# A change to a kernel

A Trainium2 kernel in raw Bass. Each change is traced through the code before it is run; then its result is given, and at the end why.

## The inputs

The reference program's inputs, by name, type and shape:

~~~text
x: float32 [32, 256, 256]
ctx_1024: float32 [32, 120, 256]
mask_S2_ik0: int32 [120]
L0_attn_Wq: float32 [256, 256]
L0_attn_bq: float32 [256]
L0_attn_Wk: float32 [256, 256]
L0_attn_bk: float32 [256]
L0_attn_Wv: float32 [256, 256]
L0_attn_bv: float32 [256]
L0_attn_Wo: float32 [256, 256]
L0_attn_bo: float32 [256]
L0_attn_Wq_lsr: float32 [16, 16, 32]
L0_attn_Wk_lsr: float32 [16, 16, 32]
L0_xattn_qkv_w: float32 [768, 256]
L0_xattn_proj_w: float32 [256, 256]
L0_xattn_proj_b: float32 [256]
L0_ffn_W_r: float32 [256, 256]
L0_ffn_W_k: float32 [256, 256]
L0_ffn_W_v: float32 [256, 256]
L0_ffn_mu_r: float32 [256]
L0_ffn_mu_k: float32 [256]
~~~

## The kernel

This version passes the check below. Parts that the changes do not touch are left out, as marked.

~~~python
from contextlib import ExitStack
import concourse.bass as bass
from concourse import mybir
F32 = mybir.dt.float32
F32R = mybir.dt.float32r
BF16 = mybir.dt.bfloat16
I32 = mybir.dt.int32
ALU = mybir.AluOpType
ACT = mybir.ActivationFunctionType
AX_X = mybir.AxisListType.X
P = 128
RING = 3
HEADS, DH, RANK = 16, 16, 32
EPS = 1e-5
MASKED = -1e30
XATTN_HEADS = 8
IN, SCORES, PROBS, CROSS, FFN = range(5)
LAST_SKEW = FFN
ONES_ROW = 48
STACK_ROWS = ONES_ROW + 2
VW = 32
class Batch:
    def __init__(self, at, skew):
        self.n = at - skew
        self.slot = self.n % RING
        self.turn = self.n // RING
    def chunks_done(self, order, c):
        return len(order) * self.n + order.index(c) + 1
    def dma_count(self, dmas):
        return (self.turn + 1) * (16 * dmas)
def decoder_layer(nc, x, x_turned, ctx_turned, mask_in, Wq, bq, WkT, bk, WvT, bv, WoT, bo, Wq_lsr_turned, Wk_lsr_turned,
                  Wxq, Wxk, WxvT, WpT, proj_b, WrT, WkfT, WvfT, mu_r, mu_k, out):
    B, T, C = x.shape
    M = ctx_turned.shape[2]
    NT, KC = T // P, C // P
    XSCALE = float(C // XATTN_HEADS) ** -0.5
    assert NT == 2 and KC == 2 and M <= P and C == HEADS * DH
    es = ExitStack()
    with es:
        def sb(name, shape, dt=F32):
            return es.enter_context(nc.sbuf_tensor(name, shape, dt))
        def ps(name, shape, dt=F32):
            return es.enter_context(nc.psum_tensor(name, shape, dt))
        def sem(name):
            return es.enter_context(nc.semaphore(name))
# ... lines 46 to 57 left out
        SPLIT = ("Wk", "Wv", "Wo", "Wr", "Wkf", "Wvf")
# ... lines 59 to 63 left out
        BQ, BK, BV, MUR, MUK = range(5)
# ... lines 65 to 69 left out
        x_in = sb("x_in", [P, KC, T])
        xT = [[sb(f"xT_{part}{r}", [P, KC, T], F32R) for part in ("hi", "lo")] for r in range(RING)]
        parts = [sb(f"parts{s}", [P, KC, 2, T], F32R) for s in range(2)]
        stack = [[sb(f"stack{s}_{r}", [P, HEADS // 2, T], F32R) for r in range(RING)] for s in range(2)]
# ... lines 74 to 124 left out
        x3 = sum3
        parts_dram = [[nc.dram_tensor(f"parts_dram{s}_{r}", [KC * P, 2, T], F32, kind="Internal").ap()
# ... lines 127 to 132 left out
        def sems(*names):
            return {n: sem(n) for n in names}
        filled = sems(*["f_" + n for n in ("q", "k", "v", "mT", "yT", "z1", "x1T", "s2", "g", "z2",
                                           "kx", "vx", "x2T", "k3", "r3", "v3", "yu")])
        s_filled, t_filled = sem("s_filled"), sem("t_filled")
        o_filled = [sem(f"o_filled{c}") for c in range(2)]
        exp_done = [sem(f"exp_done{c}") for c in range(6)]
        a_ = sems("xT_hi", "q_hi", "k_hi", "v_ready", "yT_hi", "x1T_ready", "a_exp_done", "g_ready",
                  "vx_ready", "x2T_ready", "k_relu_done", "r_tanh_done", "k_act_ready", "xk_hi", "xr_hi", "k_act_hi",
                  "kxT_ready",
                  "x1_ready", "x2_ready")
        x3_ready = [sem(f"x3_ready{j}") for j in range(NT)]
        max_done = [sem(f"max_done{c}") for c in range(6)]
        yu_ready = [sem(f"yu_ready{c}") for c in range(2)]
        v_ = sems("xT_lo", "yT_lo", "q_lo", "k_lo", "o_inverse", "y_ready", "shift_done", "shift_hi", "shift_lo",
                  "s2_max_done", "s2_neg_done", "s2_rec_done", "a_ready", "sum1_done", "sum2_done", "sum3_done",
                  "gated_done", "xr_ready", "xk_ready", "xk_lo", "k_act_lo")
# ... lines 150 to 155 left out
        offset_done = [sem(f"offset_done{i}") for i in range(3)]
        x_loaded = sem("x_loaded")
        parts_saved = [[sem(f"parts_saved{s}_{r}") for r in range(RING)] for s in range(2)]
        stack_loaded = [sem(f"stack_loaded{r}") for r in range(RING)]
        shift_loaded = [sem(f"shift_loaded{r}") for r in range(RING)]
        ctx_loaded = [sem(f"ctx_loaded{r}") for r in range(2)]
        x_res_loaded = sem("x_res_loaded")
        out_saved = sem("out_saved")
        loaded_first, loaded_rest = sem("loaded_first"), sem("loaded_rest")
        weight_names = raw_names + ["Wxv", "Wp"]
        weight_loaded = {n: (loaded_first, 16 * 2) if i < 2 else (loaded_rest, 16 * (len(weight_names) - 2))
                         for i, n in enumerate(weight_names)}
        lsr_loaded = sem("lsr_loaded")
        bias_loaded = sem("bias_loaded")
        small_loaded = sem("small_loaded")
        consts_ready = sem("consts_ready")
        consts_step = sem("consts_step")
        dve_consts = sem("dve_consts")
        ident_ready = sem("ident_ready")
        block_diag_ready = sem("block_diag_ready")
        v_zeroed = sem("v_zeroed")
        w_split = sem("w_split")
        w_ready = sem("w_ready")
        setup_filled = sem("setup_filled")
        setup_taken = sem("setup_taken")
        def wait(eng, s, count):
            if count > 0:
                eng.wait_ge(s, count)
        BANK_USERS = [
            [("q", IN, v_["q_lo"]), ("x2T", FFN, a_["x2T_ready"]),
             ("x1T", CROSS, a_["x1T_ready"]), ("s2", CROSS, a_["a_exp_done"]), ("r3", FFN, a_["r_tanh_done"]),
             ("mT", SCORES, v_["shift_done"]), ("z2", CROSS, v_["sum2_done"]), ("vx", PROBS, a_["vx_ready"])],
            [("yT", CROSS, v_["yT_lo"]), ("z1", CROSS, v_["sum1_done"]), ("k", IN, v_["k_lo"]),
             ("v", SCORES, a_["v_ready"]), ("k3", FFN, a_["k_relu_done"]), ("g", CROSS, a_["g_ready"]),
             ("v3", FFN, v_["gated_done"]), ("kx", PROBS, a_["kxT_ready"])],
        ]
        WHERE = {u[0]: (bank, i) for bank in range(2) for i, u in enumerate(BANK_USERS[bank])}
        def bank_of(what):
            return ps_m[WHERE[what][0]]
        def bank_free(pe, what, at):
            bank, i = WHERE[what]
            users = BANK_USERS[bank]
            for back in range(1, 3 * len(users)):
                j = (i - back) % len(users)
                _, skew, read = users[j]
                at_j = at + (i - back - j) // len(users)
                if live(at_j, skew):
                    pe.wait_ge(read, Batch(at_j, skew).n + 1)
                    break
            return ps_m[bank]
        NARROW = (0, 1)
        S_ORDER = [0, 2, 3, 1, 4, 5]
        T_ORDER = [0, 2, 3, 1, 4, 5]
        def chunk_heads(c):
            return range(8 * c, 8 * c + 8) if c in NARROW else range(4 * (c - 2), 4 * (c - 2) + 4)
        def column(c, h):
            width = P if c in NARROW else T
            return 512 * (h % 2) + width * ((h - chunk_heads(c)[0]) // 2)
        def before(order, c, b):
            i = order.index(c)
            return (order[i - 1], b.n + 1) if i else (order[-1], b.n)
        block = es.enter_context(nc.Block())
        def flat(t):
            return t[:].rearrange("p a b -> p (a b)")
        def live(at, skew):
            return 0 <= Batch(at, skew).n < B
        def run_steps(step, ahead=0, between=None):
            for t in range(B + LAST_SKEW + ahead):
                step(t)
                if t == 0 and between:
                    between()
        @block.sync
        def _(sp):
            for i, v in enumerate((Wq_lsr_turned, Wk_lsr_turned)):
                sp.dma_start(lsrT[:, i], v.rearrange("r (a h) d -> r a (h d)", a=KC)).then_inc(lsr_loaded, 16)
            def load_weight(n):
                dst = raw[n] if n in raw else wT[n][:]
                sp.dma_start(dst, weight_dram[n].rearrange("(a p) c -> p a c", p=P)).then_inc(weight_loaded[n][0], 16)
            def load_column(i, v, loaded):
                with nc.allow_non_contiguous_dma(reason="256 values to a column"):
                    sp.dma_start(cols[:, i, :], v.rearrange("(a p) -> p a", p=P)).then_inc(loaded, 16)
            for n in weight_names[:2]:
                load_weight(n)
            sp.dma_start(x_in[:], x_turned[0, :, :].rearrange("(k p) t -> p k t", p=P)).then_inc(x_loaded, 16)
            load_column(BQ, bq, bias_loaded)
            load_column(BK, bk, bias_loaded)
            for n in weight_names[2:]:
                load_weight(n)
            for i, v in ((BV, bv), (MUR, mu_r), (MUK, mu_k)):
                load_column(i, v, small_loaded)
            for i, v in enumerate((bo, proj_b)):
                sp.dma_start(rows[:, i, :], v.rearrange("(o c) -> o c", o=1)).then_inc(small_loaded, 16)
            sp.dma_start(mask_i[:], mask_in.rearrange("(m o) -> m o", o=1)).then_inc(small_loaded, 16)
            def tokens(ap, n):
                return ap[n, :, :]
            def load_x(b):
                wait(sp, v_["xT_lo"], b.n)
                sp.dma_start(x_in[:], tokens(x_turned, b.n).rearrange("(k p) t -> p k t", p=P)).then_inc(x_loaded, 16)
            def step(at):
                if live(at, IN) and at > 0:
                    load_x(Batch(at, IN))
                at = at - 1
                b = Batch(at, IN)
                if live(at, PROBS):
                    c = Batch(at, PROBS)
                    wait(sp, v_["sum1_done"], c.n)
                    sp.dma_start(x_res[:], tokens(x, c.n).rearrange("(j p) c -> p j c", p=P)).then_inc(x_res_loaded, 16)
                if live(at, IN):
                    if b.n == 0:
                        sp.wait_ge(consts_ready, 1)
                    if b.n >= RING:
                        before_it = Batch(at - 3, IN)
                        sp.wait_ge(t_filled, before_it.chunks_done(T_ORDER, T_ORDER[-1]))
                    for s, ready, which in ((0, "q_lo", (0, 0, 1)), (1, "k_lo", (0, 1, 0))):
                        sp.wait_ge(v_[ready], b.n + 1)
                        sp.dma_start(parts_dram[s][b.slot].rearrange("(a p) w t -> p a w t", p=P), parts[s][:].bitcast(F32)) \
                            .then_inc(parts_saved[s][b.slot], 16)
                        sp.wait_ge(parts_saved[s][b.slot], b.dma_count(1))
                        for g in range(2):
                            for row, part in enumerate(which):
                                src = parts_dram[s][b.slot].rearrange("(j g d) w t -> g w d j t", g=2, d=DH)[g, part]
                                r0 = 64 * g + DH * row
                                sp.dma_start(stack[s][b.slot][r0:r0 + DH].bitcast(F32), src) \
                                    .then_inc(stack_loaded[b.slot], 16)
                if live(at, SCORES):
                    c = Batch(at, SCORES)
                    wait(sp, filled["f_vx"], c.n - 1)
                    sp.dma_start(ctxT[c.n % 2][:], tokens(ctx_turned, c.n).rearrange("(k p) m -> p k m", p=P)) \
                        .then_inc(ctx_loaded[c.n % 2], 16)
                if live(at, SCORES):
                    c = Batch(at, SCORES)
                    sp.wait_ge(v_["shift_lo"], c.n + 1)
                    for g in range(2):
                        for part in range(2):
                            r0 = 64 * g + ONES_ROW + part
                            sp.dma_start(stack[0][c.slot][r0:r0 + 1].bitcast(F32),
                                         shift_parts[8 * g:8 * g + 8, part, :].bitcast(F32)).then_inc(shift_loaded[c.slot], 16)
                if live(at, FFN):
                    c = Batch(at, FFN)
                    for j in range(NT):
                        sp.wait_ge(x3_ready[j], c.n + 1)
                        sp.dma_start(tokens(out, c.n)[j * P:(j + 1) * P, :], x3[:, j, :]).then_inc(out_saved, 16)
            run_steps(step, ahead=1)
            sp.wait_ge(out_saved, 16 * NT * B)
        @block.tensor
        def _(pe):
            bank_no = [0]
            def setup_bank():
                n = bank_no[0]
                bank_no[0] += 1
                return setup_banks[n]
            pe.wait_ge(lsr_loaded, 32)
            bank = setup_bank()
            for a in range(KC):
                last = nc.tensor.matmul(bank[:, a * P:(a + 1) * P], lsrT[:, 0, a, :], lsrT[:, 1, a, :],
                                        start=True, stop=True)
            last.then_inc(setup_filled, 1)
# ... lines 313 to 327 left out
            def other_weights():
# ... lines 329 to 336 left out
                pe.wait_ge(dve_consts, 1)
                pe.wait_ge(consts_ready, 1)
                pe.wait_ge(w_ready, len(SPLIT))
                for a in range(KC):
# ... lines 341 to 347 left out
                pe.wait_ge(setup_taken, SETUP_TOTAL)
            def turn_tiles(bank, src):
                for k in range(KC):
                    for j in range(NT):
                        last = nc.tensor.transpose(bank[:, k * T + j * P:k * T + (j + 1) * P],
                                                   src[:, j, k * P:(k + 1) * P], ident[:])
                return last
            def rows_out(bank, w, src):
                n = src.shape[-1]
                for a in range(KC):
                    for k in range(KC):
                        last = nc.tensor.matmul(bank[:, a * n:(a + 1) * n], w[:, k, a * P:(a + 1) * P], src[:, k, :],
                                                start=(k == 0), stop=(k == KC - 1))
                return last
            def tokens_out(bank, src, w, tiles=NT, rows=P):
                for j in range(tiles):
                    for k in range(KC):
                        last = nc.tensor.matmul(bank[0:rows, j * C:(j + 1) * C], src[:, k, j * P:j * P + rows], w[:, k, :],
                                                start=(k == 0), stop=(k == KC - 1))
                return last
            def split_terms(w, src):
                return [(w_hi[w], src[0]), (w_hi[w], src[1]), (w_lo[w], src[0])]
            def rows_out_split(bank, w, src):
                for a in range(KC):
                    terms = [(ww[:, k, a * P:(a + 1) * P], ss[:, k, :]) for k in range(KC) for ww, ss in split_terms(w, src)]
                    for e, (ww, ss) in enumerate(terms):
                        last = nc.tensor.matmul(bank[:, a * T:(a + 1) * T], ww, ss, start=(e == 0),
                                                stop=(e == len(terms) - 1))
                return last
            def tokens_out_split(bank, src, w):
                for j in range(NT):
                    terms = [(ss[:, k, j * P:(j + 1) * P], ww[:, k, :]) for k in range(KC) for ww, ss in split_terms(w, src)]
                    for e, (ss, ww) in enumerate(terms):
                        last = nc.tensor.matmul(bank[:, j * C:(j + 1) * C], ss, ww, start=(e == 0),
                                                stop=(e == len(terms) - 1))
                return last
            def scores(b, c, target, free, free_count, done, left, right, mask):
                wait(pe, free, free_count)
                heads = chunk_heads(c)
                rows_at = 0 if (c in NARROW) == (left is stack[0]) else P
                width, col = (P, rows_at) if c in NARROW else (T, 0)
                for h in heads:
                    r0 = 64 * (h % 2)
                    at_h = column(c, h)
                    o = target[:, at_h:at_h + width]
                    first_in_bank = h - heads[0] < 2
                    rows_n = STACK_ROWS if left is stack[1] else ONES_ROW
                    nc.tensor.matmul(o, left[b.slot][r0:r0 + rows_n, h // 2, rows_at:rows_at + P],
                                     right[b.slot][r0:r0 + rows_n, h // 2, col:col + width],
                                     start=first_in_bank, stop=False, skip_group_check=True)
                for half in range(2):
                    o = target[:, half * 512:(half + 1) * 512]
                    if c in NARROW:
                        last = nc.tensor.matmul(o, identb[:], mask[:].rearrange("p a b -> p (a b)"),
                                                start=False, stop=True, skip_group_check=True)
                    else:
                        o = o.rearrange("p (n w) -> p n w", n=2)
                        o = o[:, :, P:2 * P] if left is stack[0] else o[:, :, 0:P]
                        last = nc.tensor.matmul(o, identb[:], mask[:, 0:2, :], start=False, stop=True,
                                                skip_group_check=True)
                last.then_inc(done, 1)
            def step(at):
                A, Sb, Pb, X, F = (Batch(at, s) for s in range(5))
                on = [live(at, s) for s in range(5)]
                def S(c):
                    if on[SCORES]:
                        if c == S_ORDER[0]:
                            pe.wait_ge(stack_loaded[Sb.slot], Sb.dma_count(12))
                        prev, count = before(S_ORDER, c, Sb)
                        scores(Sb, c, ps_s, max_done[prev], count, s_filled, stack[0], stack[1], mask_s)
                def Tr(c):
                    if on[PROBS]:
                        if c == T_ORDER[0]:
                            pe.wait_ge(shift_loaded[Pb.slot], Pb.dma_count(4))
                        prev, count = before(T_ORDER, c, Pb)
                        scores(Pb, c, ps_t, exp_done[prev], count, t_filled, stack[1], stack[0], mask_t)
                def PV(half):
                    if not on[PROBS]:
                        return
                    b = Pb
                    wait(pe, v_["y_ready"], b.n)
                    if half == 0:
# ... lines 430 to 432 left out
                    for g in (2 * half, 2 * half + 1):
                        at_g = T * (g % 2)
                        for tile in range(NT):
                            for j in range(4):
# ... lines 437 to 440 left out
                                last = nc.tensor.matmul(ps_o[VW * j:VW * (j + 1), half, at_g + T - width:at_g + T],
                                                        v_pad[b.slot][:, tile, h, :], p[c][:, at_h:at_h + width],
                                                        start=(tile == 0 and g == 2 * half), stop=(tile == 1),
                                                        skip_group_check=True)
                    last.then_inc(o_filled[half], 1)
# ... lines 446 to 459 left out
                if on[IN]:
                    bank = bank_free(pe, "q", at)
                    pe.wait_ge(v_["xT_lo"], A.n + 1)
                    rows_out_split(bank, "Wq", xT[A.slot]).then_inc(filled["f_q"], 1)
                Tr(2)
                if on[CROSS]:
# ... lines 466 to 474 left out
                if on[IN]:
                    bank = bank_free(pe, "k", at)
                    rows_out_split(bank, "Wk", xT[A.slot]).then_inc(filled["f_k"], 1)
                S(1)
                Tr(1)
# ... lines 480 to 483 left out
                if on[SCORES]:
                    bank = bank_free(pe, "v", at)
                    pe.wait_ge(v_["xT_lo"], Sb.n + 1)
                    tokens_out_split(bank, xT[Sb.slot], "Wv").then_inc(filled["f_v"], 1)
                S(4)
                Tr(4)
# ... lines 490 to 508 left out
                if on[CROSS]:
# ... lines 510 to 514 left out
                    last.then_inc(filled["f_g"], 1)
                if on[SCORES]:
                    bank = bank_free(pe, "mT", at)
                    pe.wait_ge(max_done[5], Sb.n + 1)
                    for i in range(NT):
                        last = nc.tensor.transpose(bank[0:HEADS, i * P:(i + 1) * P],
# ... lines 521 to 527 left out
                if on[CROSS]:
# ... lines 529 to 531 left out
                    for j in range(NT):
                        last = nc.tensor.matmul(bank[:, j * C:(j + 1) * C], vx[X.slot][:, j * P:(j + 1) * P], g_sb[:],
                                                start=True, stop=True)
                    last.then_inc(filled["f_z2"], 1)
                PV(1)
                if on[PROBS]:
                    bank = bank_free(pe, "kx", at)
                    pe.wait_ge(ctx_loaded[Pb.n % 2], (Pb.n // 2 + 1) * 16)
                    rows_out(bank, wx_fold, ctxT[Pb.n % 2]).then_inc(filled["f_kx"], 1)
                if on[PROBS]:
                    bank = bank_free(pe, "vx", at)
                    tokens_out(bank, ctxT[Pb.n % 2], wT["Wxv"], tiles=1, rows=M).then_inc(filled["f_vx"], 1)
            run_steps(step, between=other_weights)
        @block.scalar
        def _(act):
            def step(at):
                A, Sb, Pb, X, F = (Batch(at, s) for s in range(5))
                on = [live(at, s) for s in range(5)]
                def exp(c):
                    if not on[PROBS]:
                        return
                    act.wait_ge(t_filled, Pb.chunks_done(T_ORDER, c))
                    half = c if c in NARROW else (c - 2) // 2
                    wait(act, o_filled[half], Pb.n)
                    nc.scalar.activation(p[c][:], ps_t[:], ACT.Exp).then_inc(exp_done[c], 1)
                def split_hi(b, s, name, bias, what):
                    act.wait_ge(filled["f_" + what], b.n + 1)
                    prev = Batch(at - 1, IN)
                    if prev.n >= 0:
                        act.wait_ge(parts_saved[s][prev.slot], prev.dma_count(1))
                    bank = ps_m[WHERE[what][0]]
                    for a in range(KC):
                        last = nc.scalar.activation(parts[s][:, a, 0, :], bank[:, a * T:(a + 1) * T], ACT.Identity,
                                                    bias=bias[a])
                    last.then_inc(a_[name], 1)
                def normalise(i, b, dst, src, done):
                    act.wait_ge(offset_done[i], b.n + 1)
                    for j in range(NT):
                        last = nc.scalar.activation(dst[:, j, :], src[:, j, :], ACT.Identity, bias=offset[i][:, j:j + 1],
                                                    scale=rstd[i][:, j:j + 1])
                    last.then_inc(a_[done], 1)
                def take_out(half):
                    if on[PROBS]:
                        act.wait_ge(o_filled[half], Pb.n + 1)
                        wait(act, filled["f_yu"], Pb.n)
                        nc.scalar.copy(yu_flat[:, half * 512:(half + 1) * 512], ps_o[:, half, :]) \
                            .then_inc(yu_ready[half], 1)
                if on[IN]:
                    act.wait_ge(x_loaded, (A.n + 1) * 16)
                    wait(act, filled["f_v"], A.n - 2)
                    nc.scalar.copy(flat(xT[A.slot][0]), flat(x_in)).then_inc(a_["xT_hi"], 1)
                X1, F1 = Batch(at - 1, CROSS), Batch(at - 1, FFN)
                exp(0)
                if on[CROSS]:
# ... lines 586 to 594 left out
                if live(at - 1, FFN):
                    act.wait_ge(offset_done[2], F1.n + 1)
                    for j in range(NT):
                        nc.scalar.activation(x3[:, j, :], sum3[:, j, :], ACT.Identity, bias=offset[2][:, j:j + 1],
                                             scale=rstd[2][:, j:j + 1]).then_inc(x3_ready[j], 1)
                if on[FFN]:
                    act.wait_ge(filled["f_x2T"], F.n + 1)
# ... lines 602 to 620 left out
                if on[SCORES]:
                    act.wait_ge(filled["f_v"], Sb.n + 1)
                    wait(act, o_filled[1], Sb.n - 2)
                    for j in range(NT):
                        last = nc.scalar.copy(v_pad[Sb.slot][:, j, :, 0:DH],
# ... lines 626 to 664 left out
                if on[PROBS]:
                    act.wait_ge(filled["f_kx"], Pb.n + 1)
                    wait(act, filled["f_s2"], Pb.n - 2)
                    nc.scalar.copy(flat(kxT[Pb.slot]), bank_of("kx")[:, 0:KC * M]).then_inc(a_["kxT_ready"], 1)
                if on[PROBS]:
                    act.wait_ge(filled["f_vx"], Pb.n + 1)
                    wait(act, filled["f_z2"], Pb.n - 2)
                    nc.scalar.copy(vx[Pb.slot][:], bank_of("vx")[0:M, 0:C]).then_inc(a_["vx_ready"], 1)
            act.wait_ge(setup_taken, SETUP_FIRST)
            run_steps(step, ahead=1)
        @block.vector
        def _(dve):
            taken, splits = [0], [0]
            def setup_take():
                n = taken[0]
                dve.wait_ge(setup_filled, n + 1)
                taken[0] += 1
                return setup_banks[n]
            def split(n, value, done):
                nc.vector.tensor_copy(flat(w_hi[n]), value).then_inc(w_split, 1)
                splits[0] += 1
                dve.wait_ge(w_split, splits[0])
                nc.vector.tensor_tensor(flat(w_lo[n]), value, flat(w_hi[n]).bitcast(F32), ALU.subtract).then_inc(done, 1)
            def split_loaded(n):
                dve.wait_ge(*weight_loaded[n])
                split(n, raw[n].rearrange("p a c -> p (a c)"), w_ready)
            def copy_bank(dst):
                bank = setup_take()
                nc.vector.tensor_copy(dst, bank[:, 0:dst.shape[-1]]).then_inc(setup_taken, 1)
            for r in range(RING):
                nc.vector.memset(v_pad[r][:, :, :, DH:VW], 0.0).then_inc(v_zeroed, 1)
            dve.wait_ge(v_zeroed, RING)
            for r in range(RING):
                nc.vector.memset(v_pad[r][:, :, :, DH:DH + 1], 1.0).then_inc(v_zeroed, 1)
            bank = setup_take()
            dve.wait_ge(block_diag_ready, 1)
# ... lines 701 to 710 left out
            def other_weights():
                dve.wait_ge(small_loaded, 16 * 6)
                nc.vector.tensor_scalar(keep[:], mask_i[:], 0.0, None, ALU.not_equal)
                dve.wait_ge(ident_ready, 1)
                for a in range(KC):
                    last = nc.vector.tensor_scalar(bv_rep[:, a, :], ident[:], 0.0, cols[:, BV, a:a + 1], ALU.mult, ALU.add)
                last.then_inc(dve_consts, 1)
                for n in SPLIT[1:]:
                    split_loaded(n)
                copy_bank(flat(wx_fold))
                copy_bank(c1[:])
                copy_bank(pb_rep[:])
                assert taken[0] == SETUP_TOTAL
                dve.wait_ge(setup_taken, SETUP_TOTAL)
                dve.wait_ge(w_ready, len(SPLIT))
                dve.wait_ge(consts_ready, 1)
            def step(at):
                A, Sb, Pb, X, F = (Batch(at, s) for s in range(5))
                on = [live(at, s) for s in range(5)]
                def row_maxima(c):
                    if not on[SCORES]:
                        return
                    dve.wait_ge(s_filled, Sb.chunks_done(S_ORDER, c))
                    if c == S_ORDER[0]:
                        wait(dve, filled["f_mT"], Sb.n)
                    heads = chunk_heads(c)
                    tile = 0 if c in NARROW else 1
                    j0, nj = heads[0] // 2, len(heads) // 2
                    nc.vector.tensor_reduce(row_max[:, tile, :, j0:j0 + nj],
                                            ps_s[:].rearrange("p (g j w) -> p g j w", j=nj, g=2), AX_X, ALU.max) \
                        .then_inc(max_done[c], 1)
                def split_lo(b, s, hi, lo, bias, what):
                    dve.wait_ge(a_[hi], b.n + 1)
                    bank = ps_m[WHERE[what][0]]
                    for a in range(KC):
                        last = nc.vector.scalar_tensor_tensor(parts[s][:, a, 1, :], bank[:, a * T:(a + 1) * T], bias[a],
                                                              parts[s][:, a, 0, :].bitcast(F32),
                                                              op0=ALU.add, op1=ALU.subtract)
                    last.then_inc(v_[lo], 1)
                def stats(i, b, src, summed):
                    dve.wait_ge(summed, b.n + 1)
                    wait(dve, mv_done[i], b.n)
                    for j in range(NT):
                        last = nc.vector.bn_stats(bn[i][:, j, :], src[:, j, :])
                    last.then_inc(bn_done[i], 1)
                    dve.wait_ge(bn_done[i], b.n + 1)
                    wait(dve, offset_done[i], b.n)
                    nc.vector.memset(pause[:], 0.0)
                    for j in range(NT):
                        last = nc.vector.bn_aggr(mv[i][:, j, :], bn[i][:, j, :])
                    last.then_inc(mv_done[i], 1)
                def attention_out():
                    heads = ps_o[:].rearrange("p i (h e) -> p i h e", e=VW)
                    dve.wait_ge(filled["f_yu"], X.n + 1)
                    nc.vector.reciprocal(o_rec[:], heads[:, :, :, DH]).then_inc(v_["o_inverse"], 1)
                    dve.wait_ge(v_["o_inverse"], X.n + 1)
                    wait(dve, filled["f_yT"], X.n)
                    for i in range(NT):
                        last = nc.vector.tensor_tensor(y[:, i], heads[:, i, :, 0:DH],
                                                       o_rec[:, i, :].unsqueeze(2).to_broadcast([P, HEADS, DH]), ALU.mult)
                    last.then_inc(v_["y_ready"], 1)
                def mix(dst, mu, ready):
                    for k in range(KC):
                        last = nc.vector.scalar_tensor_tensor(dst[:, k, :], dx[:, k, :], cols[:, mu, k:k + 1],
                                                              x2T[:, k, 0:T], op0=ALU.mult, op1=ALU.add)
                    last.then_inc(v_[ready], 1)
                def low_of(value, t, hi, lo):
                    dve.wait_ge(a_[hi], F.n + 1)
                    nc.vector.tensor_tensor(t[1][:], value[:], t[0][:].bitcast(F32), ALU.subtract).then_inc(v_[lo], 1)
                def turned_lo(b, what, dst, used):
                    dve.wait_ge(a_[what + "_hi"], b.n + 1)
                    wait(dve, *used)
                    nc.vector.tensor_tensor(flat(dst[1]), bank_of(what)[:], flat(dst[0]).bitcast(F32), ALU.subtract) \
                        .then_inc(v_[what + "_lo"], 1)
                if on[IN]:
                    dve.wait_ge(a_["xT_hi"], A.n + 1)
                    wait(dve, filled["f_v"], A.n - 2)
                    nc.vector.tensor_tensor(flat(xT[A.slot][1]), flat(x_in), flat(xT[A.slot][0]).bitcast(F32),
                                            ALU.subtract).then_inc(v_["xT_lo"], 1)
                if on[CROSS]:
                    attention_out()
# ... lines 792 to 837 left out
                if on[SCORES]:
                    dve.wait_ge(filled["f_mT"], Sb.n + 1)
                    prev = Batch(at - 1, SCORES)
                    if prev.n >= 0:
                        dve.wait_ge(shift_loaded[prev.slot], prev.dma_count(4))
                    nc.vector.tensor_scalar(shift, bank_of("mT")[0:HEADS, 0:T], -1.0, None, ALU.mult) \
                        .then_inc(v_["shift_done"], 1)
                if on[FFN]:
                    low_of(k_act_f32, k_act, "k_act_hi", "k_act_lo")
                if on[SCORES]:
                    dve.wait_ge(v_["shift_done"], Sb.n + 1)
                    nc.vector.tensor_copy(shift_parts[:, 0, :], shift).then_inc(v_["shift_hi"], 1)
                    dve.wait_ge(v_["shift_hi"], Sb.n + 1)
                    nc.vector.tensor_tensor(shift_parts[:, 1, :], shift, shift_parts[:, 0, :].bitcast(F32),
                                            ALU.subtract).then_inc(v_["shift_lo"], 1)
# ... lines 853 to 863 left out
                if on[FFN]:
                    dve.wait_ge(v_["gated_done"], F.n + 1)
                    wait(dve, out_saved, F.n * (16 * NT))
                    nc.vector.scalar_tensor_tensor(flat(sum3), flat(gated), 0.5, flat(x2),
                                                   op0=ALU.mult, op1=ALU.add).then_inc(v_["sum3_done"], 1)
# ... lines 869 to 872 left out
        def _(pool):
            done = [0]
            def link(ins):
                done[0] += 1
                ins.then_inc(consts_step, 1)
                pool.wait_ge(consts_step, done[0])
            g = nc.gpsimd
            link(g.memset(ident[:], 0.0))
            g.affine_select(out=ident[:], in_=ident[:], compare_op=ALU.not_equal, fill=1.0, base=0,
                            pattern=[[-1, P]], channel_multiplier=1).then_inc(ident_ready, 1)
            pool.wait_ge(ident_ready, 1)
            link(g.memset(block_diag, 1.0))
            bd = block_diag.rearrange("p (g e) -> p g e", e=DH)
            link(g.affine_select(out=bd, in_=bd, compare_op=ALU.is_ge, fill=0.0, base=0,
                                 pattern=[[-DH, P // DH], [0, DH]], channel_multiplier=1))
            g.affine_select(out=bd, in_=bd, compare_op=ALU.is_ge, fill=0.0, base=DH - 1,
                            pattern=[[DH, P // DH], [0, DH]], channel_multiplier=-1).then_inc(block_diag_ready, 1)
            for t, value in ((ones_row, 1.0), (neg_half, -0.5), (eps, EPS), (minus_one, -1.0)):
                link(g.memset(t[:], value))
            for r in range(RING):
                for h in range(2):
                    link(g.memset(stack[1][r][64 * h + 32:64 * h + 64].bitcast(F32), 1.0))
            link(g.tensor_copy(identb[:], ident[:]))
            link(g.memset(mask_s[:], 0.0))
            link(g.memset(mask_t[:], 0.0))
            link(g.affine_select(out=mask_s[:], in_=mask_s[:], compare_op=ALU.is_ge, fill=MASKED, base=0,
                                 pattern=[[0, 4], [-1, P]], channel_multiplier=1))
            link(g.affine_select(out=mask_t[:], in_=mask_t[:], compare_op=ALU.is_ge, fill=MASKED, base=0,
                                 pattern=[[0, 4], [1, P]], channel_multiplier=-1))
            g.memset(x2T[:, :, 0:1], 0.0).then_inc(consts_ready, 1)
            pool.wait_ge(setup_taken, SETUP_TOTAL)
            def inverse_deviation(i, b):
                pool.wait_ge(mv_done[i], b.n + 1)
                wait(pool, (a_["x1_ready"], a_["x2_ready"], x3_ready[1])[i], b.n)
                g.tensor_tensor(var[i][:], mv[i][:, :, 1], eps[:], ALU.add).then_inc(var_done[i], 1)
                g.tensor_tensor(neg_mean[i][:], mv[i][:, :, 0], minus_one[:], ALU.mult).then_inc(neg_mean_done[i], 1)
                pool.wait_ge(var_done[i], b.n + 1)
                g.tensor_tensor(rstd[i][:], var[i][:], neg_half[:], ALU.pow).then_inc(rstd_done[i], 1)
                pool.wait_ge(neg_mean_done[i], b.n + 1)
                pool.wait_ge(rstd_done[i], b.n + 1)
                g.tensor_tensor(offset[i][:], neg_mean[i][:], rstd[i][:], ALU.mult).then_inc(offset_done[i], 1)
            def step(at):
                A, Sb, Pb, X, F = (Batch(at, s) for s in range(5))
                on = [live(at, s) for s in range(5)]
                if on[CROSS]:
                    pool.wait_ge(x_res_loaded, (X.n + 1) * 16)
                    g.tensor_tensor(x_res[:], x_res[:], c1[:].unsqueeze(1).to_broadcast([P, NT, C]), ALU.add) \
                        .then_inc(g_["x_c_ready"], 1)
                if live(at - 1, FFN):
                    inverse_deviation(2, Batch(at - 1, FFN))
                if on[CROSS]:
                    inverse_deviation(0, X)
                if on[FFN]:
                    pool.wait_ge(a_["x2T_ready"], F.n + 1)
                    wait(pool, v_["xr_ready"], F.n)
                    g.tensor_tensor(dx[:], x2T[:, :, 1:1 + T], x2T[:, :, 0:T], ALU.subtract) \
                        .then_inc(g_["dx_done"], 1)
                if on[FFN]:
                    pool.wait_ge(a_["xr_hi"], F.n + 1)
                    g.tensor_tensor(xr[1][:], xr_f32[:], xr[0][:].bitcast(F32), ALU.subtract) \
                        .then_inc(g_["xr_lo"], 1)
                if on[CROSS]:
                    pool.wait_ge(a_["x1_ready"], X.n + 1)
                    pool.wait_ge(filled["f_x1T"], X.n + 1)
                    g.tensor_tensor(x1p[:], x1[:], pb_rep[:].unsqueeze(1).to_broadcast([P, NT, C]), ALU.add) \
                        .then_inc(g_["x1p_ready"], 1)
                if on[CROSS]:
                    inverse_deviation(1, X)
            run_steps(step, ahead=1)
SETUP_FIRST = 3
SETUP_TOTAL = SETUP_FIRST + 3
_INS = {'x': ('x', None), 'x_turned': ('x', (0, 2, 1)), 'ctx_turned': ('ctx_1024', (0, 2, 1)),
# ... lines 945 to 952 left out
def kernel(**inputs):
# ... lines 954 to 959 left out
    for name, (source, axes, *third) in _INS.items():
# ... lines 961 to 965 left out
        args.append(nc.dram_tensor(f"in_{name}", a.shape, _mybir.dt.from_np(a.dtype), kind="ExternalInput").ap())
    shape = np.shape(inputs['x'])
    args.append(nc.dram_tensor("out_x", shape, _mybir.dt.float32, kind="ExternalOutput").ap())
# ... lines 969 to 972 left out
~~~

## The check

Each version is built for the chip and then run in the instruction-level simulator with its race detector on. The run must end, and the outputs must be finite and agree with the reference within bounds. A version can fail by a data race, a semaphore race, a deadlock, NaN or inf, wrong values, a read of memory that it has not written, or a refusal by the build. The simulator fills memory that was never written with NaN and refuses most reads of bytes that still belong to an earlier tile. The race detector takes semaphore waits and drains, with what follows from them, as order. Queue order serves between TensorE's matmuls and transposes, except in the row-tile case below; on another engine it does not order a compute instruction's write after an earlier compute instruction's read, whatever the distance. It also counts as data races, when nothing orders them, two engines on one PSUM bank and 32-partition quadrant, reads included; two matmuls from different row tiles of one tiling mode into one bank and quadrant; and two Pool instructions in which different Q7 cores both read or both write the same 16 partitions, the cores being counted from each operand's start partition. A wait on an engine's compute instruction covers its earlier compute instructions. Most reads of SBUF or PSUM bytes last written under another tensor's name are refused, padding included.

## Change 1, to the kernel above

~~~diff
--- before.py
+++ after.py
@@ -14,7 +14,7 @@
 EPS = 1e-5
 MASKED = -1e30
 XATTN_HEADS = 8
-IN, SCORES, PROBS, CROSS, FFN = range(5)
+IN, SCORES, PROBS, CROSS, FFN = 0, 2, 3, 4, 5
 LAST_SKEW = FFN
 ONES_ROW = 48
 STACK_ROWS = ONES_ROW + 2
@@ -169,6 +169,7 @@
         bias_loaded = sem("bias_loaded")
         small_loaded = sem("small_loaded")
         consts_ready = sem("consts_ready")
+        ones_ready = [sem(f"ones_ready{r}") for r in range(RING)]
         consts_step = sem("consts_step")
         dve_consts = sem("dve_consts")
         ident_ready = sem("ident_ready")
@@ -248,53 +249,57 @@
             sp.dma_start(mask_i[:], mask_in.rearrange("(m o) -> m o", o=1)).then_inc(small_loaded, 16)
             def tokens(ap, n):
                 return ap[n, :, :]
-            def load_x(b):
-                wait(sp, v_["xT_lo"], b.n)
-                sp.dma_start(x_in[:], tokens(x_turned, b.n).rearrange("(k p) t -> p k t", p=P)).then_inc(x_loaded, 16)
+            def save_parts(b, s, ready):
+                if b.n >= RING:
+                    sp.wait_ge(stack_loaded[b.slot], Batch(b.n - RING, IN).dma_count(12))
+                sp.wait_ge(v_[ready], b.n + 1)
+                sp.dma_start(parts_dram[s][b.slot].rearrange("(a p) w t -> p a w t", p=P), parts[s][:].bitcast(F32)) \
+                    .then_inc(parts_saved[s][b.slot], 16)
+            def load_stack(b, s, which):
+                sp.wait_ge(parts_saved[s][b.slot], b.dma_count(1))
+                for g in range(2):
+                    for row, part in enumerate(which):
+                        src = parts_dram[s][b.slot].rearrange("(j g d) w t -> g w d j t", g=2, d=DH)[g, part]
+                        r0 = 64 * g + DH * row
+                        sp.dma_start(stack[s][b.slot][r0:r0 + DH].bitcast(F32), src) \
+                            .then_inc(stack_loaded[b.slot], 16)
             def step(at):
-                if live(at, IN) and at > 0:
-                    load_x(Batch(at, IN))
-                at = at - 1
                 b = Batch(at, IN)
+                if live(at, IN):
+                    save_parts(b, 0, "q_lo")
+                if live(at - 1, FFN):
+                    c = Batch(at - 1, FFN)
+                    for j in range(NT):
+                        sp.wait_ge(x3_ready[j], c.n + 1)
+                        sp.dma_start(tokens(out, c.n)[j * P:(j + 1) * P, :], x3[:, j, :]).then_inc(out_saved, 16)
+                if live(at, IN):
+                    save_parts(b, 1, "k_lo")
+                if live(at + 1, IN):
+                    sp.wait_ge(v_["xT_lo"], b.n + 1)
+                    sp.dma_start(x_in[:], tokens(x_turned, b.n + 1).rearrange("(k p) t -> p k t", p=P)).then_inc(x_loaded, 16)
                 if live(at, PROBS):
                     c = Batch(at, PROBS)
                     wait(sp, v_["sum1_done"], c.n)
                     sp.dma_start(x_res[:], tokens(x, c.n).rearrange("(j p) c -> p j c", p=P)).then_inc(x_res_loaded, 16)
-                if live(at, IN):
-                    if b.n == 0:
-                        sp.wait_ge(consts_ready, 1)
-                    if b.n >= RING:
-                        before_it = Batch(at - 3, IN)
-                        sp.wait_ge(t_filled, before_it.chunks_done(T_ORDER, T_ORDER[-1]))
-                    for s, ready, which in ((0, "q_lo", (0, 0, 1)), (1, "k_lo", (0, 1, 0))):
-                        sp.wait_ge(v_[ready], b.n + 1)
-                        sp.dma_start(parts_dram[s][b.slot].rearrange("(a p) w t -> p a w t", p=P), parts[s][:].bitcast(F32)) \
-                            .then_inc(parts_saved[s][b.slot], 16)
-                        sp.wait_ge(parts_saved[s][b.slot], b.dma_count(1))
-                        for g in range(2):
-                            for row, part in enumerate(which):
-                                src = parts_dram[s][b.slot].rearrange("(j g d) w t -> g w d j t", g=2, d=DH)[g, part]
-                                r0 = 64 * g + DH * row
-                                sp.dma_start(stack[s][b.slot][r0:r0 + DH].bitcast(F32), src) \
-                                    .then_inc(stack_loaded[b.slot], 16)
                 if live(at, SCORES):
                     c = Batch(at, SCORES)
                     wait(sp, filled["f_vx"], c.n - 1)
                     sp.dma_start(ctxT[c.n % 2][:], tokens(ctx_turned, c.n).rearrange("(k p) m -> p k m", p=P)) \
                         .then_inc(ctx_loaded[c.n % 2], 16)
-                if live(at, SCORES):
-                    c = Batch(at, SCORES)
                     sp.wait_ge(v_["shift_lo"], c.n + 1)
                     for g in range(2):
                         for part in range(2):
                             r0 = 64 * g + ONES_ROW + part
                             sp.dma_start(stack[0][c.slot][r0:r0 + 1].bitcast(F32),
                                          shift_parts[8 * g:8 * g + 8, part, :].bitcast(F32)).then_inc(shift_loaded[c.slot], 16)
-                if live(at, FFN):
-                    c = Batch(at, FFN)
-                    for j in range(NT):
-                        sp.wait_ge(x3_ready[j], c.n + 1)
-                        sp.dma_start(tokens(out, c.n)[j * P:(j + 1) * P, :], x3[:, j, :]).then_inc(out_saved, 16)
+                if live(at, IN):
+                    if b.n >= RING:
+                        before_it = Batch(b.n - RING, IN)
+                        sp.wait_ge(t_filled, before_it.chunks_done(T_ORDER, T_ORDER[-1]))
+                    load_stack(b, 0, (0, 0, 1))
+                    if b.n < RING:
+                        sp.wait_ge(ones_ready[b.n], 2)
+                    load_stack(b, 1, (0, 1, 0))
             run_steps(step, ahead=1)
             sp.wait_ge(out_saved, 16 * NT * B)
         @block.tensor
@@ -407,8 +412,8 @@
                                                 skip_group_check=True)
                 last.then_inc(done, 1)
             def step(at):
-                A, Sb, Pb, X, F = (Batch(at, s) for s in range(5))
-                on = [live(at, s) for s in range(5)]
+                A, Sb, Pb, X, F = (Batch(at, s) for s in (IN, SCORES, PROBS, CROSS, FFN))
+                on = {s: live(at, s) for s in (IN, SCORES, PROBS, CROSS, FFN)}
                 def S(c):
                     if on[SCORES]:
                         if c == S_ORDER[0]:
@@ -545,8 +550,8 @@
         @block.scalar
         def _(act):
             def step(at):
-                A, Sb, Pb, X, F = (Batch(at, s) for s in range(5))
-                on = [live(at, s) for s in range(5)]
+                A, Sb, Pb, X, F = (Batch(at, s) for s in (IN, SCORES, PROBS, CROSS, FFN))
+                on = {s: live(at, s) for s in (IN, SCORES, PROBS, CROSS, FFN)}
                 def exp(c):
                     if not on[PROBS]:
                         return
@@ -725,8 +730,8 @@
                 dve.wait_ge(w_ready, len(SPLIT))
                 dve.wait_ge(consts_ready, 1)
             def step(at):
-                A, Sb, Pb, X, F = (Batch(at, s) for s in range(5))
-                on = [live(at, s) for s in range(5)]
+                A, Sb, Pb, X, F = (Batch(at, s) for s in (IN, SCORES, PROBS, CROSS, FFN))
+                on = {s: live(at, s) for s in (IN, SCORES, PROBS, CROSS, FFN)}
                 def row_maxima(c):
                     if not on[SCORES]:
                         return
@@ -889,9 +894,11 @@
                             pattern=[[DH, P // DH], [0, DH]], channel_multiplier=-1).then_inc(block_diag_ready, 1)
             for t, value in ((ones_row, 1.0), (neg_half, -0.5), (eps, EPS), (minus_one, -1.0)):
                 link(g.memset(t[:], value))
-            for r in range(RING):
+            def ones_rows(r):
                 for h in range(2):
-                    link(g.memset(stack[1][r][64 * h + 32:64 * h + 64].bitcast(F32), 1.0))
+                    g.memset(stack[1][r][64 * h + 32:64 * h + 64].bitcast(F32), 1.0).then_inc(ones_ready[r], 1)
+                    pool.wait_ge(ones_ready[r], h + 1)
+            ones_rows(0)
             link(g.tensor_copy(identb[:], ident[:]))
             link(g.memset(mask_s[:], 0.0))
             link(g.memset(mask_t[:], 0.0))
@@ -900,6 +907,9 @@
             link(g.affine_select(out=mask_t[:], in_=mask_t[:], compare_op=ALU.is_ge, fill=MASKED, base=0,
                                  pattern=[[0, 4], [1, P]], channel_multiplier=-1))
             g.memset(x2T[:, :, 0:1], 0.0).then_inc(consts_ready, 1)
+            pool.wait_ge(consts_ready, 1)
+            for r in range(1, RING):
+                ones_rows(r)
             pool.wait_ge(setup_taken, SETUP_TOTAL)
             def inverse_deviation(i, b):
                 pool.wait_ge(mv_done[i], b.n + 1)
@@ -912,8 +922,8 @@
                 pool.wait_ge(rstd_done[i], b.n + 1)
                 g.tensor_tensor(offset[i][:], neg_mean[i][:], rstd[i][:], ALU.mult).then_inc(offset_done[i], 1)
             def step(at):
-                A, Sb, Pb, X, F = (Batch(at, s) for s in range(5))
-                on = [live(at, s) for s in range(5)]
+                A, Sb, Pb, X, F = (Batch(at, s) for s in (IN, SCORES, PROBS, CROSS, FFN))
+                on = {s: live(at, s) for s in (IN, SCORES, PROBS, CROSS, FFN)}
                 if on[CROSS]:
                     pool.wait_ge(x_res_loaded, (X.n + 1) * 16)
                     g.tensor_tensor(x_res[:], x_res[:], c1[:].unsqueeze(1).to_broadcast([P, NT, C]), ALU.add) \
~~~

### Trace

1. Hunks in order.
 - Skews: IN 0, SCORES 2, PROBS 3, CROSS 4, FFN 5, so `LAST_SKEW` is 5.
 - Three new semaphores `ones_ready[r]`.
 - sync: `load_x` is replaced by an inline load of `x_in`; `save_parts` (parts to `parts_dram`) and `load_stack` (`parts_dram` to `stack`) are separated; the output save moves to `live(at - 1, FFN)`; the `consts_ready` wait goes.
 - tensor, scalar, vector, Pool: `Batch` and `on` are built from the named skews, `on` as a dict.
 - Pool: the memsets of `stack[1][r]` rows 32..63 and 96..127 leave `link`; ring 0 stays early, rings 1 and 2 follow `consts_ready`.

2. Indexing. Keys 0, 2, 3, 4, 5 serve `on[IN]` to `on[FFN]`; a list of five would have failed at `on[5]`. The tensor engine runs steps 0..B+4, and FFN batch B-1 falls at B+4. With `ahead=1`, sync reaches B+5, where `live(at - 1, FFN)` gives batch B-1. Its final wait of 32B matches two saves per batch. Parts of the step bodies are left out, so their use of `on` and the skews is unseen.

3. `x_in`. Batch 0 comes from the prologue. At sync step n the load of n+1 waits `xT_lo >= n+1`, and DVE's `xT_lo` itself waited for `xT_hi`, so both readers are finished. At step B-1 `live(B, IN)` is false. The scalar engine's `(A.n + 1) * 16` still matches one load per batch.

4. `xT` ring. Is three deep enough now that v is two steps behind q? At step n, slot n%3 is written after `f_v >= n-2`, so v of batch n-3 is done, issued at tensor step n-1. Step 3 writes slot 0 after `f_v >= 1`, from step 2. q and k of that batch are earlier still on TensorE, whose matmuls complete in program order. The slots alive at step n are n, n-1 and n-2, which are distinct.

5. `parts` and `parts_dram`. `split_hi` waits `parts_saved[s]` of batch n-1 before rewriting `parts[s]`; sync issues that save in step n-1. The DRAM slot is rewritten in `save_parts`, which no longer follows the `t_filled` wait. Can it overtake the old reads? For n=3 it waits `stack_loaded[0] >= Batch(0, IN).dma_count(12)` = 192. `load_stack` issues 2 x 3 DMAs per s, 12 for both, 192 increments. For n=6 the count is 384. Thus every old DRAM read has landed. The Trainium skill's DMA page says only the full increment shows completion, and this is the full one.

6. `stack` reuse. Batch n's load at n>=3 waits `t_filled >= 6(n-3)+6`. Batch n-3 is in PROBS at step n, so this is the last transposed chunk of the same step. For n=3 the value is 6, for n=4 it is 12. The S reads of that slot were at step n-1. S at step n reads n-2, a different slot. First need of the new data is S at step n+2, which waits 192 per turn. The next turn's increments come only after that tensor wait, so no later increment can meet it.

7. Shift rows. For batch c they go to rows 48, 49, 112, 113 of `stack[0][c.slot]` at sync step c+2. S reads only 48 rows per group, ending at 47 and 111, so it does not overlap. Old Tr readers of c-3 ran at step c, before mT of c at step c+2, whose `f_mT` leads to `shift_lo`. Tr of c at step c+3 waits four DMAs, 64 per turn. The first `shift_loaded` wait in DVE for the following batch is also met from the preceding sync step.

8. Constant rows. Dropping `consts_ready` raises the question of who writes rows 48 and 49 of `stack[1]` before Tr reads them, and whether the memset may overwrite loaded rows 32..47. `ones_rows(r)` gives increments for h=0 and h=1; sync waits `ones_ready[b.n] >= 2` for batches 0, 1, 2 before the s=1 loads. Those loads therefore follow both memsets, and the full `stack_loaded` count carries the order to the tensor engine. The s=0 loads touch no Pool-written bytes. Ring slots 3 onward keep their ones, because loads write only 48 rows per group. Masks and `identb` are still ordered by the tensor engine's `consts_ready` wait in `other_weights`, after step 0 and before S at step 2.

9. Pool neighbours. Each ones memset is followed by its own wait. `consts_step` counts only remaining `link` calls, so its totals agree with `done[0]`. The x2T memset is now followed by a `consts_ready` wait before rings 1 and 2. DVE waits the same semaphore later; there is one increment. Pool needs nothing from sync in this part, so the sync wait on `ones_ready` ends.

10. PSUM banks. `bank_free` derives turns from the skews. At step 1, q finds itself eight users back and waits `q_lo >= 1`. At step 2, mT finds q of step 2; v finds k of step 2. At step 3, q finds mT of step 2 (`shift_done >= 1`). Even the sparse case B=1 keeps mT within range: 5 + 16 = 21 places back, below 24. v is 17 back. The printed list remains the issue order.

11. Deadlock, walking sync step n. `q_lo` n needs `x_loaded` from step n-1 and tensor work fed by stacks of n-2 and shifts of n-3, loaded at steps n-2 and n-1. `x3_ready` for FFN of n-1 needs the early part of scalar and Pool step n; Pool first needs `x_res_loaded` of n-4, issued at sync step n-1. `k_lo` n follows z1's `sum1_done`, fed by that same residual. Next `sum1_done >= n-3` for `x_res` is CROSS batch n-4, in step n. ctxT needs vx of batch n-4, at step n-1. `shift_lo` n-2 needs mT, behind the work already enabled. The final `t_filled` is in tensor step n. DVE's sum3 wait on `out_saved` is for batch n-6, issued by this step's output save before anything that needs sum3. Could scalar `k_hi` n wait on a later save? It waits batch n-1's, from sync step n-1. No cycle appears in printed lines.

12. First and last trips: sync step 0 saves q and k of batch 0, loads x of 1, then loads both stacks. Step 1 has only IN work elsewhere. From step B onward IN is off and the rest drains. The added semaphores number three; the printed ones stay far from the 256 the Trainium skill's overview gives. No new SBUF or PSUM tensor is added.

13. Weighing. The riskiest new access is the `parts_dram` save ahead of the `t_filled` wait, closed by `stack_loaded[b.slot]` at the full count of 12 DMAs. Next is the ones memset against the s=1 loads, closed by `ones_ready[b.n] >= 2`. No fault follows from the printed lines. What remains is unseen code that may depend on the old distance of IN. The forecast is a pass.

Verdict before the run: it passes the check (chance of passing: 88 in 100).

### Result

The version passed the check. It also gave the right result on a Trainium2 chip.

## Why change 1 passed

A near version failed with a data race:

~~~text
RaceCondition: Serialization hazard (Pool instruction with Q7 core 0 writing SBUF partitions 32-47 then Pool instruction with Q7 core 2 writing SBUF partitions 32-47): the earlier instruction is Pool instruction #15 and engine Pool is only synchronized with Pool instructions through #14 when the current instruction issues; two Q7 cores both reading, or both writing, the same 16 SBUF partitions at the same time can corrupt data and hang the Pool engine (seen on trn2 hardware). Make the Pool engine wait for the earlier instruction's completion before it issues the current one.
Earlier instruction:
[cut]
~~~

From that version to this one:

~~~diff
--- before.py
+++ after.py
@@ -898,4 +898,5 @@
                 for h in range(2):
                     g.memset(stack[1][r][64 * h + 32:64 * h + 64].bitcast(F32), 1.0).then_inc(ones_ready[r], 1)
+                    pool.wait_ge(ones_ready[r], h + 1)
             ones_rows(0)
             link(g.tensor_copy(identb[:], ident[:]))
@@ -907,4 +908,5 @@
                                  pattern=[[0, 4], [1, P]], channel_multiplier=-1))
             g.memset(x2T[:, :, 0:1], 0.0).then_inc(consts_ready, 1)
+            pool.wait_ge(consts_ready, 1)
             for r in range(1, RING):
                 ones_rows(r)
~~~

The weak place is Pool's setup. The message counts Q7 cores from the operand's start partition: a memset starting at 32 has core 0 on partitions 32-47, while an instruction starting at 0 has core 2 there. Two cores writing the same 16 partitions need a completion wait between the instructions; this rule comes from the message.

The old loop got that wait from `link`, which ends in `pool.wait_ge(consts_step, done[0])`. `ones_rows` drops `link`, but keeps a wait after each memset: `pool.wait_ge(ones_ready[r], h + 1)`. The near version lacked it. Its message says core 0 wrote 32-47, then core 2 wrote 32-47. The likely pair is the h=0 memset of `ones_rows(0)` and `link(g.tensor_copy(identb[:], ident[:]))`; the h=1 memset between them starts at 96 and leaves 32-47 alone. The printed numbering does not itself name the pair.

`pool.wait_ge(consts_ready, 1)` covers the mirror case: the x2T memset from partition 0, then the ring 1 memset from 32. Leaving out only that wait was not run.

The constants still reach their reader in order: sync waits `ones_ready[b.n]` for 2 before the s=1 loads.

The trace in hindsight. Step 9 came closest: it noted that "Each ones memset is followed by its own wait" and that `consts_ready` is waited on before rings 1 and 2, but it never asked which Q7 core writes which partitions. Step 13 named the `parts_dram` save as the riskiest access; the near run failed in Pool's setup instead. The pass was therefore forecast without stating the rule that the near version broke.

Step 8 is false in "Ring slots 3 onward keep their ones": `RING` is 3, so the slots are 0 to 2, and it is batches 3 onward that reuse them.

Step 2 left the unseen step bodies open, and steps 10 and 11 relied on printed lines only. The clean run settles those doubts for the tested input; the B=1 case in step 10 is not shown as run.

To carry over. When Pool memsets that start at partition 32 or 96 are taken out of a helper that waits after each instruction, count the Q7 cores from each operand's start partition and check for a completion wait between them and neighbours that start at 0, on both sides.
